# A change to a kernel

A Trainium2 kernel in raw Bass. Each change is traced through the code before it is run; then its result is given, and at the end why.

## The inputs

From the reference program:

~~~python
kernel_name = 'mk_conv_preact_d2_conv_nchw256_75f7cd'
~~~

The reference program's inputs, by name, type and shape:

~~~text
x: float32 [4, 256, 64, 64]
L0_conv_Wq: float32 [32, 256]
L0_conv_bq: float32 [32]
L0_conv_Wk: float32 [32, 256]
L0_conv_bk: float32 [32]
L0_conv_Wv: float32 [256, 256]
L0_conv_bv: float32 [256]
L0_conv_gamma: float32 [1]
L1_conv_w1: float32 [32, 256]
L1_conv_b1: float32 [32]
L1_conv_g1: float32 [32]
L1_conv_be1: float32 [32]
L1_conv_m1: float32 [32]
L1_conv_v1: float32 [32]
L1_conv_w2: float32 [256, 528]
L1_conv_b2: float32 [256]
L1_conv_g2: float32 [256]
L1_conv_be2: float32 [256]
L1_conv_m2: float32 [256]
L1_conv_v2: float32 [256]
~~~

## The kernel

This version passes the check below. Parts that the changes do not touch are left out, as marked.

~~~python
from contextlib import ExitStack
import concourse.bass as bass
from concourse import mybir
B, C, HW = 4, 256, 4096
CK = C // 8
MID = 32
PAIRS = MID * (MID + 1) // 2
P = 128
CH = 512
NCH = HW // CH
NT = HW // P
QT = CH // P
# ... lines 13 to 24 left out
KEPT_STEPS = (1, 3, 5, 7)
KEPT = len(KEPT_STEPS)
# ... lines 27 to 39 left out
STEPS = NCH * NT
# ... lines 41 to 43 left out
def build(nc, x, wq, wk, wv, w1, w2, vec, ident, gmean, sel, out):
# ... lines 45 to 49 left out
    with ctx:
# ... lines 51 to 63 left out
        hth = sb("hth", [P, NT, C + 1], f16)
        htl = sb("htl", [P, NT, C], f16)
# ... lines 66 to 187 left out
        LASTB = B - 1
        SHARED = NCH * LASTB
# ... lines 190 to 209 left out
        def slot_of(job):
# ... lines 211 to 215 left out
            return (VORD.index(c) if kind == "v" else c) % RING
# ... lines 217 to 267 left out
        ALL = B * NT * NCH
        TILES = B * NT
# ... lines 270 to 283 left out
        def count_of(tile, r):
            return KEPT * (tile - FIRST_TILE) + r
        def casts_until(m):
            return sum(k % KEPT not in HIGH_BY_ACT for k in range(m + 1))
        def kept_step(m):
            return NCH * (FIRST_TILE + m // KEPT) + KEPT_STEPS[m % KEPT]
        def landed(m):
            return kt_in[m % KT_RING], 16 * (m // KT_RING + 1)
        def is_kept_tile(tile):
            return FIRST_TILE <= tile < TILES
# ... lines 294 to 308 left out
        def _(sp):
# ... lines 310 to 330 left out
            def spread_high(b, c, e):
                sp.wait_ge(qk_hi, qk_made(b, c))
                at, to = slice((c + e) * CH, (c + e + 1) * CH), keys_at(b * NCH + c + e)
                q, k = slice(64 * e, 64 * e + 32), slice(64 * e + 32, 64 * e + 64)
                sp.dma_start(fst[0:32, b % 2, at], qkh0[q]).then_inc(fg_in[0], 16)
                sp.dma_start(fst[32:64, b % 2, at], qkh0[q]).then_inc(fg_in[0], 16)
                sp.dma_start(gst[0:32, to], qkh0[k]).then_inc(fg_in[0], 16)
                sp.dma_start(gst[64:96, to], qkh0[k]).then_inc(fg_in[0], 16)
            def spread_low(b, c):
                sp.wait_ge(qk_lo, qk_made(b, c))
                for e in range(2):
                    at, to = slice((c + e) * CH, (c + e + 1) * CH), keys_at(b * NCH + c + e)
                    q, k = slice(64 * e, 64 * e + 32), slice(64 * e + 32, 64 * e + 64)
                    sp.dma_start(fst[64:96, b % 2, at], qkl0[q]).then_inc(fg_in[0], 16)
                    sp.dma_start(gst[32:64, to], qkl0[k]).then_inc(fg_in[0], 16)
            def y_to_dram(n):
                sp.wait_ge(y_ok, y_made(n))
                sp.dma_start(turned.rearrange("e r n -> (e r) n"), yb0[:]).then_inc(yd_in, 16)
            def rotate_first(n):
                if n:
                    sp.wait_ge(ql_ok, 5 * n)
                sp.wait_ge(yd_in, 16 * (n // 2 + 1))
                for i in ((0, 1) if n % 2 else (1,)):
                    sp.dma_start(yb0[2 * MID * i:2 * MID * (i + 1)], turned[n % 2]).then_inc(rot_in, 16)
                for r in range(3):
                    sp.dma_start(rt0[32 * r:32 * r + 32, 4], turned[n % 2, TURNS:TURNS + 32]).then_inc(rot_in, 16)
            def rotate_groups(n):
                first = n % 2 * 2 * MID * CH
                for k in range(4):
                    sp.dma_start(rt0[32 * k:32 * k + 32, 0:4],
                                 bass.AP(turned, first + k * CH, [[CH, 32], [4 * CH, 4], [1, CH]])).then_inc(rot_in, 16)
            def turn(tile, r):
                m = count_of(tile, r)
                sp.wait_ge(kl_ok, m + 1)
                if m >= KT_RING:
                    sp.wait_ge(p_free, kept_step(m - KT_RING) + 1)
                sp.dma_start_transpose(kt[:, m % KT_RING],
                                       kb[:, m % KB_RING].rearrange("p e n -> p (e n)")).then_inc(kt_in[m % KT_RING], 16)
            def store(n, h):
                b, c = divmod(n, NCH)
                if n == B * NCH - 1 and h:
                    sp.wait_ge(res_dve, 1)
                else:
                    sp.wait_ge(res_ok, 2 * n + h + 1)
                sp.dma_start(ov[b, :, h, c * CH:(c + 1) * CH],
                             z_half(n, h)).then_inc(og_free if n < SHARED else og_last[set_of(n)], 16)
            for dst, src in ((vs[:], vec), (wqn, wq), (wkn, wk), (idn[:], ident), (gm[:], gmean)):
                sp.dma_start(dst, src).then_inc(w_in, 16)
            for c in range(2):
                load(0, c)
            sp.dma_start(wvn, wv).then_inc(wv_in, 16)
            for c in range(2, NCH):
                load(0, c)
            sp.dma_start(w1n, w1).then_inc(w1_in, 16)
            sp.dma_start(w2n, w2).then_inc(w1_in, 16)
            sp.wait_ge(fc_ok, 1)
            sp.dma_start(fst[96:P, 1], fst[96:P, 0]).then_inc(fc_in, 16)
            for c in range(NCH):
                load(1, c)
            for c in range(NCH):
                spread(c)
            for b in range(B):
                passing = iter([use for use in THROUGH if use[1] == b + 1])
                for J in range(NCH):
                    n = (b - 1) * NCH + J
                    nxt = b < LASTB and 3 <= J <= 6
                    odd, even = b and n % 2, b and n % 2 == 0
                    for t in range(NT):
# ... lines 399 to 431 stand in the diff
                        sp.dma_start(selh, sel).then_inc(sel_in, 16)
            for n in (SHARED - 2, SHARED - 1):
                for h in range(H2):
                    store(n, h)
            for c in range(NCH):
                for h in range(H2):
                    store(SHARED + c, h)
            sp.wait_ge(og_free, 16 * 2 * SHARED)
            for par in range(2):
                sp.wait_ge(og_last[par], 16 * NCH)
        @block.vector
        def _(dve):
            V = nc.vector
            s = Steps(dve, set_dve)
            g = Steps(dve, gn_dve)
            def col(k, n=1, p=P):
                return sc[0:p, k:k + n]
            def vc(k, n=1, p=P):
                return vs[0:p, k:k + n]
            carried = [0]
            def carry_wait():
                carried[0] = (carried[0] + 1) % 16
                V.memset(spare[:, carried[0]:carried[0] + 1], 0.0)
            counted = [0]
            def first_stats():
                c, h = divmod(counted[0], H2)
                counted[0] += 1
                if h == 0:
                    dve.wait_ge(x_in[0][c], 16)
                ins = V.bn_stats(bst[0][:, h, c], xb[0][:, h, c * CH:(c + 1) * CH])
                if counted[0] == H2 * NCH:
                    ins.then_inc(st_ok[0], 1)
            def over_stats(ins):
                ins.then_inc(set_dve, 1)
                s.n += 1
                if counted[0] < H2 * NCH:
                    first_stats()
                dve.wait_ge(set_dve, s.n)
            def magnitude(o, v, least, step=s):
                step(V.scalar_tensor_tensor(o, v, -1.0, v, ALU.mult, ALU.max))
                step(V.tensor_scalar(o, o, least, None, ALU.add))
            def moments(layer, n):
                if layer == 0 and n:
                    dve.wait_ge(xt_free, n * NCH)
                else:
                    dve.wait_ge(st_ok[layer], n + 1)
                carry_wait()
                for h in range(H2):
                    last = V.bn_aggr(bag[layer][:, h], bst[layer][:, h].rearrange("p c k -> p (c k)"))
                g(last)
                V.tensor_copy(gin[layer][:, :, 0], bag[layer][:, :, 0])
                g(V.tensor_tensor(gmq[layer][:], bag[layer][:, :, 0], bag[layer][:, :, 0], ALU.mult))
                V.tensor_tensor(gin[layer][:, :, 1], bag[layer][:, :, 1], gmq[layer][:], ALU.add).then_inc(gn_in, 1)
            filled = [0, 0, 0]
            def full(par):
                filled[par] += 1
                dve.wait_ge(t_mm[par], filled[par])
            def variance(layer, par):
                gs, gq, gv = gsb[layer], gmq[layer], gve[layer]
                full(par)
                V.tensor_copy(gs[:].rearrange("p h k -> p (h k)"), tps[par][:, 0:4]).then_inc(t_free[par], 1)
                dve.wait_ge(t_free[par], filled[par])
                g(V.tensor_tensor(gq[:], gs[:, :, 0], gs[:, :, 0], ALU.mult))
                g(V.tensor_tensor(gv[:], gs[:, :, 1], gq[:], ALU.subtract))
                V.tensor_scalar(gv[:], gv[:], 0.0, GN_EPS, ALU.max, ALU.add).then_inc(gn_var, 1)
            def bias(k, layer):
                dve.wait_ge(gn_pow, k + 1)
                V.scalar_tensor_tensor(nbias[layer][:], gsb[layer][:, :, 0], -1.0, rstd[layer][:], ALU.mult,
# ... lines 500 to 666 left out
            def step_piece(u):
                if u + AHEAD < ALL:
                    tile, place = divmod(u + AHEAD, NCH)
                    par, r = piece_bank(u + AHEAD), place - (NCH - KEPT)
                    if r < 0 or not is_kept_tile(tile):
# ... lines 672 to 679 left out
            def tile_max(tile):
# ... lines 681 to 689 left out
                if is_kept_tile(tile):
                    dve.wait_ge(nm_ok, tile + 1)
                    if is_kept_tile(tile - 2):
                        dve.wait_ge(kp_ok, count_of(tile - 1, 0))
                    V.tensor_scalar(kbias[:, at], nm[:, at], mw[:, 6:7], esc[:], ALU.add, ALU.mult).then_inc(kbias_ok, 1)
            def kept_high(tile, r):
                m = count_of(tile, r)
                if r in HIGH_BY_ACT:
                    return
                dve.wait_ge(kp_ok, m + 1)
                if m >= KB_RING:
                    dve.wait_ge(*landed(m - KB_RING))
                V.tensor_copy(kb[:, m % KB_RING, 0], ks[:, m % KS_RING]).then_inc(kc_ok, 1)
# ... lines 703 to 734 left out
            def product(n, grp):
                rows = rows_of(grp)
                dve.wait_ge(sel_mm, 5 * (n - SHARED) + grp + 1)
                V.tensor_tensor(product_at(n, grp), yb[set_of(n)][0:rows, :], product_at(n, grp),
                                ALU.mult).then_inc(pb_dve, 1)
# ... lines 740 to 744 left out
                        dve.wait_ge(z_mm, 2 * (before(n) + 1))
                    V.scalar_tensor_tensor(ql[k][:, grp], qh[k][:, grp], -LO, product_at(n, grp), ALU.mult,
                                           ALU.add).then_inc(ql_ok, 1)
                else:
                    V.scalar_tensor_tensor(qh[k][64:96, 4], qh[k][64:96, 4], -LO, product_at(n, 4)[64:96, :],
                                           ALU.mult,
                                           ALU.add).then_inc(ql_ok, 1)
            def project():
                early = iter([(t, c, i % 2) for i, (t, c) in enumerate(EARLY)])
                done = 0
                for part in ORDER:
                    if part[0] == "x" and ("first", 0, part[1]) not in BY_ACT:
                        normed(("first", 0, part[1]))
                    if part == ("x", 1):
                        s(V.tensor_scalar(vout[:], col(K_RV, 2), vc(V_GAMMA), None, ALU.mult))
                        s(V.tensor_scalar(gbv[:], vc(V_BV, 2), vc(V_GAMMA), None, ALU.mult))
                        mark["gbv"] = s.n
                        s(V.tensor_copy(idh[:], idn[:]))
                        mark["half"] = s.n
                    if part[0] == "qk":
                        qk_low(0, part[1], sps[part[1] % 2])
                    if part[0] == "v":
                        c, k = part[1:]
                        value_low(0, 2 * c + k, c * QT + 2 * k, h_bank(c, k))
                    if part[0] == "max":
                        for _ in range(part[1]):
                            piece_max(*next(early))
                            done += 1
                            if done == 2 * NCH:
                                tile_max(0)
                                tile_max(1)
            def values(b):
                G = b * NCH
                step_piece(G * NT - 1)
                invert(QT * G - 1)
                for f in range(2 * NCH):
                    value_low(b, f, VORD[f // 2] * QT + f % 2 * 2, value_bank(f))
                    if f in (1, 3, 5, 7):
                        normed(("v", b, VORD[RING + f // 2]))
                    if f == 2:
                        finish(G - 1, 0, 1)
                    if f == 4:
                        finish(G - 1, 1, 1)
                    if f in (5, 6):
                        second_stats(G - 1, f - 5, 1)
                    if f == 9:
                        moments(1, b - 1)
                    if f == 11:
                        low_part(G * NT)
                    if f == 13:
                        variance(1, 1)
                    if f == 15:
                        bias(second_norm(b - 1), 1)
            def attend(b):
                if b == 0:
                    low_part(0)
                for J in range(NCH):
                    G = b * NCH + J
                    n = (b - 1) * NCH + J
                    nxt = b < LASTB and 3 <= J <= 6
                    for t in range(NT):
                        u = G * NT + t
                        tile, s8 = u // NCH, u % NCH
                        if u and (t or J):
                            step_piece(u - 1)
                        if u in LOWERED and LOWERED[u] < (b + 1) * STEPS:
                            low_part(LOWERED[u])
                        if s8 == 1 and (t > 1 or J):
# ... lines 813 to 822 stand in the diff
                            product_low(n - 1, (3, 4, 7, 10, 12).index(t))
                        if J and t in (6, 8):
                            finish(G - 1, (t - 6) // 2, 1)
                        if J and t in (7, 11):
                            second_stats(G - 1, (t - 7) // 4, 1)
                        if b and t in (13, 18)[:len(NORMED[J])]:
                            if J == 0 and t == 13:
                                dve.wait_ge(gn_ok, second_norm(b - 1) + 1)
                            normed(("second", b - 1, NORMED[J][(13, 18).index(t)]))
                        if nxt and t == 15:
                            normed(("qk", b + 1, 2 * (J - 3) + 1))
                        if nxt and t == 23:
                            qk_low(b + 1, 2 * (J - 3), tps[1])
                        if b < LASTB and J in STATS:
                            for i, at in enumerate(STATS[J]):
                                if t in (at, at + 1):
                                    next_stats(b + 1, 3 * J + i, t - at)
                        if b < LASTB and J == 2:
                            if t == 20:
                                moments(0, b + 1)
                            if t == 22:
                                variance(0, 1)
                            if t == 25:
                                bias(first_norm(b + 1), 0)
                            if t == 27:
                                dve.wait_ge(gn_ok, first_norm(b + 1) + 1)
                        if b < LASTB and 2 <= J <= 5 and t == 27:
                            normed(("qk", b + 1, 2 * (J - 2)))
                        if b < LASTB and J == NCH - 1 and t in (13, 16, 19, 22):
                            normed(("v", b + 1, VORD[(13, 16, 19, 22).index(t)]))
            project()
            weights = second_weights()
            attend(0)
            for b in range(1, B):
                values(b)
                attend(b)
            LG = B * NCH - 1
            invert(TILES - 1)
            for h in range(H2):
                finish(LG, h, h)
            for h in range(H2):
                second_stats(LG, h, h)
            moments(1, LASTB)
            product_low(SHARED - 1, 0)
            variance(1, 0)
            for grp in range(1, 3):
                product_low(SHARED - 1, grp)
            bias(second_norm(LASTB), 1)
            dve.wait_ge(gn_ok, second_norm(LASTB) + 1)
            normed(("second", LASTB, 0))
            for grp in range(3, 5):
                product_low(SHARED - 1, grp)
            normed(("second", LASTB, 1))
            k = set_of(SHARED)
            dve.wait_ge(yh_ok, 1)
            V.tensor_tensor(yst[k], yb[k], yst[k], ALU.subtract).then_inc(yl_ok, 1)
            product(SHARED, 0)
            product(SHARED, 1)
            product_low(SHARED, 0)
            normed(("second", LASTB, 2))
            for grp in range(2, 5):
                product(SHARED, grp)
                product_low(SHARED, grp - 1)
            product_low(SHARED, 4)
            for c in range(NCH - 1):
                n = SHARED + c
                product(n + 1, 0)
                if c + 3 < NCH:
                    normed(("second", LASTB, c + 3))
                for grp in range(1, 5):
                    product(n + 1, grp)
# ... lines 894 to 899 left out
        def _(pool):
# ... lines 901 to 919 left out
            def low(job):
                k = JOB[job]
                pool.wait_ge(xh_ok, k + 1)
                if job in BY_ACT:
                    pool.wait_ge(xa_ok, BY_ACT.index(job) + 1)
                else:
                    pool.wait_ge(xn_ok, BY_DVE[job])
                for h in range(H2):
                    if h and job in SHARED_OUT:
                        halves_low(SHARED + job[2] - 1)
                        pool.wait_ge(xa_ok, len(BY_ACT) + SHARED_OUT.index(job) + 1)
                    last = tt(xl[:, slot_of(job), h], xn[:, k % 2, h], xh[:, slot_of(job), h], ALU.subtract)
                last.then_inc(xl_ok, 1)
            def value_bias(b, J):
                pool.wait_ge(x_in[b % 2][J], 16 * (b // 2 + 1))
                if (b, J) == (0, 0):
                    pool.wait_ge(set_dve, mark["gbv"])
                if b and J == 0:
                    made = "v", b, VORD[NCH - 1]
                    pool.wait_ge(xh_ok, JOB[made] + 1)
                    pool.wait_ge(xn_ok, BY_DVE[made])
                at = slice(J * CH, (J + 1) * CH)
                for h in range(H2):
                    last = nc.gpsimd.tensor_scalar(xb[b % 2][:, h, at], xb[b % 2][:, h, at], 1.0, gbv[:, h:h + 1],
                                                   ALU.mult, ALU.add)
                last.then_inc(bv_ok, 1)
            def kept_low(tile, r):
                m = count_of(tile, r)
                if r in HIGH_BY_ACT:
                    pool.wait_ge(kp_ok, m + 1)
                else:
                    pool.wait_ge(kc_ok, casts_until(m))
                tt(kb[:, m % KB_RING, 1], ks[:, m % KS_RING], kb[:, m % KB_RING, 0], ALU.subtract).then_inc(kl_ok, 1)
            step = Steps(pool, m_pool)
            def split_max(tile):
                pool.wait_ge(nm_ok, tile + 1)
                if tile:
                    pool.wait_ge(m_mm, tile)
                step(tt(r3[:], nm[:, tile % 2:tile % 2 + 1], mw[:, 6:7], ALU.add))
                step(tt(mrow[:, 96:97], r3[:], mw[:, 3:4], ALU.mult))
                step(tt(r2[:], mrow[:, 96:97], mw[:, 0:1], ALU.mult))
                step(tt(r1[:], r3[:], r2[:], ALU.subtract))
                step(tt(mrow[:, 97:98], r1[:], mw[:, 4:5], ALU.mult))
                step(tt(r2[:], mrow[:, 97:98], mw[:, 1:2], ALU.mult))
                step(tt(r3[:], r1[:], r2[:], ALU.subtract))
                tt(mrow[:, 98:99], r3[:], mw[:, 5:6], ALU.mult).then_inc(m_rows, 1)
            def product(n, grp):
                rows = rows_of(grp)
                pool.wait_ge(rot_in, turns_made(n))
                tt(rt0[0:rows, grp], rt0[0:rows, grp], yb0[0:rows, :], ALU.mult).then_inc(pb_ok, 1)
            def residual(n, h):
                b, c = divmod(n, NCH)
                pool.wait_ge(z_ok, 2 * n + h + 1)
                o = z_half(n, h)
                tt(o, o, xb[b % 2][:, h, c * CH:(c + 1) * CH], ALU.add).then_inc(res_ok, 1)
            power(0, 0)
            for c in range(NCH):
                low(("first", 0, c))
            for tile in range(2):
                split_max(tile)
            for b in range(B):
                if b:
                    for c in VORD[RING:]:
                        low(("v", b, c))
                    power(second_norm(b - 1), 1)
                for J in range(NCH):
                    G, n = b * NCH + J, (b - 1) * NCH + J
                    for t in range(NT):
                        tile = QT * G + t // NCH + 1
                        if (b, J, t) == (0, 1, 0):
                            pool.wait_ge(set_dve, mark["variances"])
                            tt(sc[:, K_W:K_W + 3], sc[:, K_W:K_W + 3], exps[:, 0:3], ALU.pow).then_inc(set_pool, 1)
                        if (b, J, t) == (0, 2, 20):
# ... lines 993 to 1001 stand in the diff
                            residual(n - 2, 1)
                        if t == 7 and b < LASTB and 3 <= J <= 6:
                            low(("qk", b + 1, 2 * (J - 3)))
                        if t == 9:
                            value_bias(b, J)
                        if b and t in (14, 19)[:len(NORMED[J])]:
                            low(("second", b - 1, NORMED[J][(14, 19).index(t)]))
                        if t == 16 and b < LASTB and 3 <= J <= 6:
                            low(("qk", b + 1, 2 * (J - 3) + 1))
                        if t in (14, 17, 20, 23) and b < LASTB and J == NCH - 1:
                            low(("v", b + 1, VORD[(14, 17, 20, 23).index(t)]))
                        if t == 20 and b and 1 <= n < SHARED - 1:
# ... lines 1014 to 1023 stand in the diff
            for c in range(2):
                low(("second", LASTB, c))
            for n in (SHARED - 2, SHARED - 1):
                for h in range(H2):
                    residual(n, h)
                if n == SHARED - 2:
                    low(("second", LASTB, 2))
            for c in range(NCH):
                if c + 3 < NCH:
                    low(("second", LASTB, c + 3))
                elif c + 2 < NCH:
                    halves_low(SHARED + c + 2)
                for h in range(H2 if c + 1 < NCH else 1):
                    residual(SHARED + c, h)
        @block.scalar
        def _(act):
            A = nc.scalar.activation
            act.wait_ge(set_pool, 1)
            act.wait_ge(set_dve, mark["zeros"])
            act.wait_ge(w_in, 16 * NLOADS)
            A(fst[96:P, 0], gst[96:P, 0:HW], ACT.Identity, bias=vs[96:P, V_FROW:V_FROW + 1]).then_inc(fc_ok, 1)
            act.wait_ge(set_pe, 2)
            A(wqkT[:, 0], acc[0][:, 0:256].rearrange("p (h c) -> p h c", h=2), ACT.Copy).then_inc(set_act, 1)
            act.wait_ge(wv_in, 16)
            act.wait_ge(set_dve, mark["over_v"])
            for h in range(H2):
                last = A(wvn[:, h], wvn[:, h], ACT.Copy, scale=sc[:, K_RW + h:K_RW + h + 1])
            last.then_inc(wv_ok, 1)
            act.wait_ge(set_pe, 3)
            A(wvT[:, 0], acc[2][:].rearrange("p (h c) -> p h c", h=2), ACT.Copy).then_inc(set_act, 1)
            def second_weights(part):
                act.wait_ge(set_pe, 4 + part)
                if part == 0:
                    A(w1T[:, 0], tps[1][:, 0:256].rearrange("p (h c) -> p h c", h=2), ACT.Copy)
                    A(w2r[:], tps[1][0:96, C:2 * C], ACT.Copy).then_inc(set_act, 1)
                else:
                    A(w2T[:, 0, 2 * part - 2:2 * part], tps[1][:].rearrange("p (g c) -> p g c", g=2),
                      ACT.Copy).then_inc(set_act, 1)
            def high(job):
                kind, b, c = job
                layer, k = int(kind == "second"), JOB[job]
                if c == 0:
                    act.wait_ge(gn_ok, (second_norm(b) if layer else first_norm(b)) + 1)
                if kind == "first" or kind != "second" and job not in VISIT:
                    act.wait_ge(x_in[b % 2][c], 16 * (b // 2 + 1))
                if job in VISIT:
                    act.wait_ge(xt_in, 16 * (VISIT[job] + 1))
                if LAST_THERE[job]:
                    kind0, b0, c0 = LAST_THERE[job]
                    if kind0 == "qk":
                        act.wait_ge(qk_mm, qk_made(b0, c0))
                    elif kind0 == "second":
                        act.wait_ge(y_mm, y_made(b0 * NCH + c0))
                    else:
                        act.wait_ge(h_mm, 2 * (b0 * NCH + (c0 if kind0 == "first" else VORD.index(c0)) + 1))
                for h in range(H2):
                    src = xt[:, h] if job in VISIT else xb[b % 2][:, h, c * CH:(c + 1) * CH]
                    last = A(xh[:, slot_of(job), h], src, ACT.Identity, bias=nbias[layer][:, h:h + 1],
                             scale=rstd[layer][:, h:h + 1])
                last.then_inc(xh_ok, 1)
                if job in BY_ACT:
                    act.wait_ge(xl_ok, k - 1)
                    for h in range(H2):
                        last = A(xn[:, k % 2, h], xb[0][:, h, c * CH:(c + 1) * CH], ACT.Identity,
                                 bias=nbias[0][:, h:h + 1], scale=rstd[0][:, h:h + 1])
                    last.then_inc(xa_ok, 1)
            def second_half(job):
# ... lines 1091 to 1114 left out
            def kept_powers(tile, r):
                m = count_of(tile, r)
                act.wait_ge(kbias_ok, tile - FIRST_TILE + 1)
                if r in HIGH_BY_ACT:
                    if m >= KB_RING:
                        act.wait_ge(*landed(m - KB_RING))
                    A(kb[:, m % KB_RING, 0], ks[:, m % KS_RING], ACT.Exp, bias=kbias[:, tile % 2:tile % 2 + 1],
                      scale=esc[:])
                A(ks[:, m % KS_RING], ks[:, m % KS_RING], ACT.Exp, bias=kbias[:, tile % 2:tile % 2 + 1],
                  scale=esc[:]).then_inc(kp_ok, 1)
            def divide(tile):
                act.wait_ge(rinv_ok, tile + 1)
                k = tile % QT
                A(ot[:, k], acc[tile % 2][:, 0:C], ACT.Copy, scale=rinv[:, k:k + 1]).then_inc(ot_act, 1)
            def y_out(n, bank):
                act.wait_ge(y_mm, y_made(n))
                last = n - 1 if n <= SHARED else n - 2
                if 0 <= last and n != SHARED + 1:
                    act.wait_ge(qh_ok, 5 * (last + 1))
                A(yb[set_of(n)], bank[:], ACT.Relu, bias=t1a[:], scale=s1a[:]).then_inc(y_ok, 1)
            def halves_high(n):
                act.wait_ge(y_ok, y_made(n))
                A(yst[set_of(n)], yb[set_of(n)], ACT.Copy,
                  scale=vs[:, V_LOW:V_LOW + 1]).then_inc(yh_ok, 1)
            def product_high(n, grp):
                k, rows = halves_set(n), rows_of(grp)
                if n < SHARED:
                    act.wait_ge(pb_ok, 5 * n + grp + 1)
                else:
                    act.wait_ge(pb_dve, 5 * (n - SHARED) + grp + 1)
                if grp == 0 and before(n) is not None:
                    act.wait_ge(z_mm, 2 * (before(n) + 1))
                if n == SHARED - 1 and grp == 0:
                    act.wait_ge(p_free, B * STEPS)
                A(qh[k][0:rows, grp], product_at(n, grp), ACT.Copy, scale=1.0 / LO).then_inc(qh_ok, 1)
            def z_out(n, h, bank):
                act.wait_ge(z_mm, 2 * n + h + 1)
                if n >= SHARED + 2:
                    act.wait_ge(og_last[set_of(n)], 32 * ((n - SHARED) // 2))
                elif 0 < 2 * n + h <= 2 * SHARED - 4:
                    act.wait_ge(og_free, 16 * (2 * n + h))
                A(z_half(n, h), bank[:], ACT.Relu, bias=t2[:, h:h + 1], scale=sc2[:, h:h + 1]).then_inc(z_ok, 1)
            def project():
                for part in ORDER:
                    if part[0] == "x":
                        high(("first", 0, part[1]))
                    if part[0] == "qk":
                        qk_high(0, part[1], sps[part[1] % 2])
                    if part[0] == "v":
                        c, k = part[1:]
                        value_high(0, 2 * c + k, c * QT + 2 * k, h_bank(c, k))
                    if part[0] == "rows":
                        row_copy(0, sps[0])
            def values(b):
                G = b * NCH
                divide(QT * G - 1)
                if b >= 2:
                    z_out((b - 1) * NCH - 2, 1, tps[1])
                for f in range(2 * NCH):
                    value_high(b, f, VORD[f // 2] * QT + f % 2 * 2, value_bank(f))
                    if f in (1, 3, 5, 7):
                        high(("v", b, VORD[RING + f // 2]))
                    if f == 9:
                        powers(G * NT)
            def attend(b):
                for J in range(NCH):
                    G, n = b * NCH + J, (b - 1) * NCH + J
                    nxt = b < LASTB and 3 <= J <= 6
                    for t in range(NT):
                        u = G * NT + t
# ... lines 1185 to 1196 stand in the diff
                            act.wait_ge(set_act, 5)
# ... lines 1198 to 1204 stand in the diff
                        if b and t in (12, 17)[:len(NORMED[J])]:
# ... lines 1206 to 1216 stand in the diff
                        if b < LASTB and J == NCH - 1 and t in (12, 15, 18, 21):
                            high(("v", b + 1, VORD[(12, 15, 18, 21).index(t)]))
            act.wait_ge(set_dve, mark["scaled_qkv"])
            project()
            attend(0)
            act.wait_ge(set_dve, mark["scales"])
            for b in range(1, B):
                values(b)
                attend(b)
            divide(TILES - 1)
            for grp in range(5):
                product_high(SHARED - 1, grp)
            for h in range(H2):
                z_out(SHARED - 2, h, acc[h])
                high(("second", LASTB, h))
            y_out(SHARED, tps[0])
            halves_high(SHARED)
            high(("second", LASTB, 2))
            z_out(SHARED - 1, 0, acc[2])
            product_high(SHARED, 0)
            product_high(SHARED, 1)
            y_out(SHARED + 1, tps[0])
            halves_high(SHARED + 1)
            product_high(SHARED, 2)
            z_out(SHARED - 1, 1, acc[3])
            second_half(("second", LASTB, 2))
            for grp in range(3, 5):
                product_high(SHARED, grp)
            for c in range(NCH):
                n = SHARED + c
                if c + 3 < NCH:
                    high(("second", LASTB, c + 3))
                if c + 1 < NCH:
                    product_high(n + 1, 0)
                    product_high(n + 1, 1)
                if c + 2 < NCH:
                    y_out(n + 2, tps[0])
                    halves_high(n + 2)
                if c + 1 < NCH:
                    for grp in range(2, 5):
                        product_high(n + 1, grp)
                        if grp == 2 and c + 3 < NCH:
                            second_half(("second", LASTB, c + 3))
                for h in range(H2):
                    z_out(n, h, acc[2 * (c % 2) + h])
        @block.tensor
        def _(pe):
            mm = nc.tensor.matmul
            pe.wait_ge(w_in, 16 * NLOADS)
            pe.wait_ge(set_pool, 1)
            pe.wait_ge(set_dve, mark["bounds"])
            mm(tps[1][:, 0:1], ones[0:CK, :], sc[0:CK, K_PR:K_PR + 1], start=True, stop=True).then_inc(set_pe, 1)
            tr = nc.tensor.transpose
            pe.wait_ge(set_dve, mark["scaled_qk"])
            for i in range(H2):
                last = tr(acc[0][:, i * P:(i + 1) * P], wqn[:, i * P:(i + 1) * P], idn[:])
            last.then_inc(set_pe, 1)
            pe.wait_ge(wv_ok, 1)
            for i in range(H2):
                at = slice(i * P, (i + 1) * P)
                for o in range(H2):
                    last = tr(acc[2][:, i * C + o * P:i * C + (o + 1) * P], wvn[:, o, at], idn[:])
            last.then_inc(set_pe, 1)
            freed = [0, 0, 0]
            def free(par):
                if freed[par]:
                    pe.wait_ge(t_free[par], freed[par])
            def fill(ins, par):
# ... lines 1285 to 1320 left out
            def piece(tile, c, par):
                free(par)
                fill(mm(pbank[par][:], gst[0:96, key_tile(tile)], fst[0:96, tile // NT % 2, c * CH:(c + 1) * CH],
                        start=True, stop=True), par)
            def step_piece(u):
                if u + AHEAD < ALL:
                    tile, place = divmod(u + AHEAD, NCH)
                    c = PIECES[place]
                    if tile >= NT and tile % NT == 0:
                        pe.wait_ge(fg_in[0], spreads(tile // NT, c))
                    piece(tile, c, piece_bank(u + AHEAD))
            def scores(u):
# ... lines 1333 to 1337 left out
                for q in range(QT):
                    at = c * CH + q * P
                    last = mm(sps[v % 2][:, q * P:(q + 1) * P], fst[:, tile // NT % 2, at:at + P],
# ... lines 1341 to 1459 left out
            def attend(b):
                for J in range(NCH):
                    G, n = b * NCH + J, (b - 1) * NCH + J
                    nxt = b < LASTB and 3 <= J <= 6
                    for t in range(NT):
                        u = G * NT + t
                        tile, s8 = u // NCH, u % NCH
                        bank, c = acc[tile % 2], CHUNK_AT[s8]
# ... lines 1468 to 1481 left out
                        if kept(u):
                            m = count_of(tile, KEPT_STEPS.index(s8))
# ... lines 1484 to 1490 left out
                        if s8 == 0 and t == 0 and J == 0 and b:
                            pe.wait_ge(h_lo, 2 * G + 12)
                        elif s8 == 0 and tile >= 2:
                            pe.wait_ge(ot_act, tile - 1)
                        for q in range(QT):
                            mm(bank[:, 0:C + 1], high[:, q], hth[:, c * QT + q], start=(s8 == 0 and q == 0), stop=False)
# ... lines 1497 to 1504 left out
                        for q in range(QT):
                            last = mm(bank[:, 0:C + 1], low[:, q], hth[:, c * QT + q], start=False,
                                      stop=(s8 == NCH - 1 and q == QT - 1))
                        last.then_inc(p_free, 1)
                        if s8 == 2 and tile + 1 < TILES:
                            rows(tile + 1, acc[2])
                        if b == 0 and (J, t) in ((1, 18), (1, 21), (2, 9)):
                            free(1)
                            second_weights(((1, 18), (1, 21), (2, 9)).index((J, t)))
# ... lines 1514 to 1527 left out
                        if nxt and t == 21:
# ... lines 1529 to 1539 left out
                        if b and 1 <= n < SHARED - 1 and t == 30:
# ... lines 1541 to 1543 left out
                            if nxt:
# ... lines 1545 to 1667 left out
~~~

## The check

Each version is built for the chip and then run in the instruction-level simulator with its race detector on. The run must end, and the outputs must be finite and agree with the reference within bounds. A version can fail by a data race, a semaphore race, a deadlock, NaN or inf, wrong values, a read of memory that it has not written, or a refusal by the build. The simulator fills memory that was never written with NaN and refuses most reads of bytes that still belong to an earlier tile. The race detector takes semaphore waits and drains, with what follows from them, as order. Queue order serves between TensorE's matmuls and transposes, except in the row-tile case below; on another engine it does not order a compute instruction's write after an earlier compute instruction's read, whatever the distance. It also counts as data races, when nothing orders them, two engines on one PSUM bank and 32-partition quadrant, reads included; two matmuls from different row tiles of one tiling mode into one bank and quadrant; and two Pool instructions in which different Q7 cores both read or both write the same 16 partitions, the cores being counted from each operand's start partition. A wait on an engine's compute instruction covers its earlier compute instructions. Most reads of SBUF or PSUM bytes last written under another tensor's name are refused, padding included.

## Change 1, to the kernel above

~~~diff
--- before.py
+++ after.py
@@ -399,33 +399,31 @@
                         tile = QT * (b * NCH + J) + t // NCH
                         if b in (1, 2) and (J, t) in PASSES:
                             pass_through(*next(passing))
-                        if t % NCH in (3, 5, 7) and is_kept_tile(tile + 1):
-                            turn(tile + 1, (3, 5, 7).index(t % NCH))
+                        if t % NCH in (2, 4, 6) and is_kept_tile(tile + 1):
+                            turn(tile + 1, t % NCH // 2 - 1)
                         if t % NCH == 1 and is_kept_tile(tile):
-                            turn(tile, 3)
-                        if t == 0 and b < LASTB and J in (5, 7):
-                            spread_low(b + 1, 2 * (J - 4))
+                            turn(tile, KEPT - 1)
                         if t == 4 and b and n >= 2:
                             store(n - 2, 1)
                             if (n - 2) // NCH + 2 < B:
                                 load((n - 2) // NCH + 2, (n - 2) % NCH)
                         if odd and t == 14:
                             rotate_first(n)
-                        if odd and t == 16:
+                        if odd and t == 17:
                             rotate_groups(n)
                         if t == 22 and b and 1 <= n < SHARED - 1:
                             store(n - 1, 0)
                         if even and t == (21 if J else 25):
                             y_to_dram(n)
-                        if even and t == (24 if J else 27):
+                        if even and t == (23 if J else 27):
                             rotate_first(n)
-                        if even and t == (26 if J else 28):
+                        if even and t == (25 if J else 29):
                             rotate_groups(n)
-                        if nxt and t == (28 if J % 2 == 0 else 24):
+                        if nxt and t == (23 if J % 2 else 27):
                             spread_high(b + 1, 2 * (J - 3), 0)
-                        if nxt and t == (30 if J % 2 == 0 else 26):
+                        if nxt and t == (25 if J % 2 else 29):
                             spread_high(b + 1, 2 * (J - 3), 1)
-                        if nxt and J % 2 and t == 28:
+                        if nxt and t == (27 if J % 2 else 31):
                             spread_low(b + 1, 2 * (J - 3))
                     if b == LASTB and J == 1:
                         sp.wait_ge(p_free, LASTB * STEPS + 1)
@@ -813,10 +811,8 @@
                             invert(tile - 1)
                         if s8 == 6 and tile + 2 < TILES:
                             tile_max(tile + 2)
-                        if s8 == 4 and is_kept_tile(tile + 1):
-                            kept_high(tile + 1, 1)
-                        if s8 == 0 and is_kept_tile(tile):
-                            kept_high(tile, 3)
+                        if s8 in (3, 7) and is_kept_tile(tile + 1):
+                            kept_high(tile + 1, s8 // 2)
                         if b == 0 and (J, t) in SECOND:
                             next(weights)
                         if b and n >= 1 and t in (3, 4, 7, 10, 12):
@@ -993,9 +989,9 @@
                             pool.wait_ge(set_dve, mark["square"])
                             tt(sc[:, K_AA:K_AA + 1], sc[:, K_A2:K_A2 + 1], exps[:, 3:4], ALU.pow).then_inc(set_pool, 1)
                         if t % NCH == 0 and is_kept_tile(tile - 1):
-                            kept_low(tile - 1, 3)
-                        if t % NCH in (2, 4, 6) and is_kept_tile(tile):
-                            kept_low(tile, (2, 4, 6).index(t % NCH))
+                            kept_low(tile - 1, KEPT - 1)
+                        if t % NCH in (1, 3, 5) and is_kept_tile(tile):
+                            kept_low(tile, t % NCH // 2)
                         if t % NCH == 7 and tile + 1 < TILES:
                             split_max(tile + 1)
                         if t == 2 and b and n >= 2:
@@ -1014,10 +1010,10 @@
                             residual(n - 1, 0)
                         if t == 23 and b < LASTB and J == 2:
                             power(first_norm(b + 1), 0)
-                        if b and n and n % 2 and t in (0, 1, 3):
-                            product(n - 1, (0, 1, 3).index(t) + 2)
-                        if b and n % 2 == 0 and t >= 30:
-                            product(n, t - 30)
+                        if b and n % 2 and t in (0, 1, 3, 4):
+                            product(n - 1, (0, 1, 3, 4).index(t) + 1)
+                        if b and n % 2 == 0 and t == 31:
+                            product(n, 0)
                         if b and n % 2 and t >= 27:
                             product(n, t - 27)
             power(second_norm(LASTB), 1)
@@ -1185,12 +1181,16 @@
                         tile, s8 = u // NCH, u % NCH
                         if (b == 0 or J or t) and not kept(u):
                             powers(u)
-                        if s8 % 2 and is_kept_tile(tile + 1):
-                            kept_powers(tile + 1, s8 // 2)
-                        if s8 == 3 and (t > 3 or J):
+                        if s8 == 4 and (t > 4 or J):
                             divide(tile - 1)
-                        if s8 == 4 and tile + 1 < TILES:
+                        if s8 == 6 and tile + 1 < TILES:
                             row_copy(tile + 1, acc[2])
+                        if s8 in (2, 4, 6) and is_kept_tile(tile + 1):
+                            kept_powers(tile + 1, s8 // 2 - 1)
+                        if s8 == 0 and (t or J) and is_kept_tile(tile):
+                            kept_powers(tile, KEPT - 1)
+                        if (J, t) == (NCH - 1, NT - 1) and b < LASTB:
+                            kept_powers(tile + 1, KEPT - 1)
                         if b == 0 and (J, t) in ((1, 20), (1, 23), (2, 11)):
                             second_weights(((1, 20), (1, 23), (2, 11)).index((J, t)))
                         if b == 0 and (J, t) == (2, 13):
@@ -1198,7 +1198,7 @@
                             A(w2T[:, 2], w2T[:, 0], ACT.Copy, scale=1.0 / LO)
                         if b == 0 and (J, t) == (2, 15):
                             A(w2r[64:96, :], w2r[64:96, :], ACT.Copy, scale=1.0 / LO).then_inc(set_act, 1)
-                        if b and J and n >= 2 and t == 2:
+                        if b and J and n >= 2 and t == 4:
                             z_out(n - 2, 1, tps[1])
                         if b and n >= 1 and t in (3, 4, 6, 7, 8):
                             product_high(n - 1, (3, 4, 6, 7, 8).index(t))
@@ -1206,11 +1206,11 @@
                             high(("second", b - 1, NORMED[J][(12, 17).index(t)]))
                         if nxt and t == 14:
                             high(("qk", b + 1, 2 * (J - 3) + 1))
-                        if b and 1 <= n < SHARED - 1 and t == 16:
+                        if b and 1 <= n < SHARED - 1 and t == 18:
                             z_out(n - 1, 0, tps[1])
-                        if b and J % 2 == 0 and t == (20 if J else 24):
+                        if b and J % 2 == 0 and t == (22 if J else 26):
                             y_out(n, tps[1])
-                        if nxt and t == 23:
+                        if nxt and t == 25:
                             qk_high(b + 1, 2 * (J - 3), tps[1])
                         if b < LASTB and 2 <= J <= 5 and t == 27:
                             high(("qk", b + 1, 2 * (J - 2)))
~~~

### Trace

1. The diff, hunk by hunk.
 - SP: `turn(tile+1, 0..2)` moves from steps 3, 5, 7 to 2, 4, 6, and r = 3 stays at step 1. `rotate_first`, `rotate_groups`, `spread_high` and `spread_low` shift by a few steps. Touched: kt_in, rot_in, fg_in[0], `kt`, `rt0`, `yb0`, `gst`, `fst`.
 - DVE: `kept_high(tile+1, s8 // 2)` at s8 = 3 and 7 (was 4, then 0 of the tile itself). Touched: kp_ok, kc_ok, `kb`, `ks`.
 - Pool: `kept_low` at 1, 3, 5 and 0. `product` for even n goes from (30, 31 | 0, 1, 3) to (31 | 0, 1, 3, 4). Touched: kl_ok, pb_ok.
 - ACT: `divide` 3 to 4, `row_copy` 4 to 6, `kept_powers` from odd steps to 2, 4, 6 and 0, with a special call at the end of a batch. `z_out`, `y_out` and `qk_high` move two steps later. Touched: kp_ok, ot_act, z_ok, y_ok, `acc[2]`, `tps[1]`.

2. Does every (tile, r) still occur once and in order on each engine?
 - ACT, tile T+1: `s8 // 2 - 1` gives 0, 1, 2 at steps 2, 4, 6 of T. Then r = 3 comes at step 0 of T+1.
 - The condition `(t or J)` drops the call at J = 0, t = 0. The line `(J, t) == (NCH - 1, NT - 1) and b < LASTB` supplies it one step earlier. For b = 0 that is tile+1 = 32, and for b = 2 it is 96.
 - This special call has no `is_kept_tile` guard, so it needs FIRST_TILE at most 32. FIRST_TILE is in the lines left out, so this is not settled here.
 - DVE: `s8 // 2` gives 1 and 3. This covers what the old code covered, and `if r in HIGH_BY_ACT: return` treats both as before.
 - Pool: `t % NCH // 2` on 1, 3, 5 gives 0, 1, 2, and KEPT-1 = 3 comes at 0.
 - SP: 2, 4, 6 give 0, 1, 2, then 3 at step 1. The kp_ok, kl_ok and kt_in sequences are unchanged.

3. Can DVE now wait ahead of ACT for ever? At T.3 it waits for kp_ok of r = 1, posted by ACT at T.4. At T.7 it waits for r = 3, posted at (T+1).0.
 - ACT at T.4 runs `powers`, then `divide(tile-1)`, then `kept_powers`. `divide` needs rinv_ok from `invert(tile - 1)`, which DVE ran at s8 = 1. kbias_ok for T+1 came from `tile_max(tile + 2)` in the previous tile.
 - `powers` needs scores from TensorE, and the waits of `scores` are left out. DVE runs `low_part(0)` before its loop, and `low_part(G*NT)` inside `values`. This suggests that `LOWERED[u]` names a later step, so DVE already leads ACT by about one step.
 - At the batch end, DVE step 31 waits for r = 3 and ACT posts it at its own step 31. No cycle is visible.

4. Does the `ks` ring block? A piece for T+2 is written by DVE during T, because `tile_max(tile + 2)` stands at T.6 and needs them all.
 - The writes of tile T+2 must reuse entries that Pool has finished. KS_RING and the reuse wait are left out.
 - r = 0 of T+1 is finished at ACT T.2 and Pool T.1, and r = 3 of tile T at step T.0. With eight entries nothing is tight. Five or six also leave the needed ACT step at or before T.6. The old `kept_high` of r = 3, at s8 = 0 of T+1, had already ruled out four.

5. Do the `kb` entries remain protected? ACT's r = 0 and r = 2 writes keep `act.wait_ge(*landed(m - KB_RING))`, and `kept_high` keeps the same wait.
 - `turn` still waits for `kl_ok, m + 1`, and for p_free before it rewrites `kt`. These order the accesses by count, so moving the calls removes no order.
 - The transposes stay on the SP queue alone. The Trainium skill's page on DMA warns of corruption only between different transposing streams, and none is added.

6. Is Pool held in a cycle by `z_out` at ACT t = 4? Pool at t = 2 runs `residual(n-2, 1)`, which waits for that z_ok.
 - ACT before it, n odd: t = 3 runs `product_high(n-1, 0)`, which needs the product from Pool t = 31 of the last J. Then t = 4 runs `z_out` before `product_high(n-1, 1)`, whose product Pool made at t = 0.
 - The later groups: Pool t = 1, 3, 4 make grp 2, 3, 4, and ACT reads them at 6, 7, 8. So `z_out` needs nothing from Pool after its t = 2.
 - For n even the five products of n-1 were made at t = 27 to 31.
 - The indexes `(0, 1, 3, 4).index(t) + 1` give 1 to 4 after grp 0, so pb_ok stays `5 * n + grp + 1`. This closes.

7. The z and store chain. `z_out(n-1, 0)` at t = 18 waits for og_free 16·(2(n-1)), which needs `store(n-2, 1)`, issued at SP t = 4. That store needs `residual(n-2, 1)`, released by ACT t = 4. Pool's residual at t = 20 and SP's store at t = 22 follow. This is consistent.

8. The y and rotation chain, J even and not 0: ACT `y_out` at 22, SP `y_to_dram` at 21, `rotate_first` 23, `rotate_groups` 25, Pool grp 0 at 31. For J = 0 these are 26, 25, 27, 29, 31.
 - `rotate_first` keeps `ql_ok, 5 * n` and the yd_in wait, so writes into `yb0` and `rt0` follow all reads by the products. `product` keeps `rot_in, turns_made(n)`. The order of the rot_in increments is unchanged.

9. DVE `qk_low` at t = 23 now stands before ACT `qk_high` at t = 25. Does ACT need DVE past step 23?
 - ACT t = 24 needs `powers` and `kept_powers(tile, 3)`, and its kbias is old. At t = 25 in a kept tile `kept(u)` skips `powers`.
 - The score for step 24 must already be on TensorE's queue by its step 23 or so. That line is not printed. The same lead is needed for DVE's own `low_part`, so the stretch looks coverable, though this is the tightest place.
 - TensorE at t = 21 writes qk into `tps[1]` after `y_out`, now at ACT 22. ACT 22 needs the score of step 22 and the rows made at step 18. The bank waits are left out.

10. Spreads. The sequence on fg_in[0] is the same: high 0, low 0, high 2, low 2, and so on. `spread_low` at t = 31 of an even J replaces t = 0 of the next J, between the turns at t = 30 and t = 1.
 - It waits for `qk_lo, qk_made(b, c)`, given by DVE t = 23. SP at t = 23 of an odd J waits for ACT t = 25. The `turn` at 22 is already issued, and nothing that ACT meets up to 25 needs a later turn.

11. `row_copy` at step 6 reads `acc[2]`, written by `rows(tile + 1, acc[2])` at TensorE step 2. Scores of T+1 begin after it. `ot_act, tile - 1` at s8 = 0 needs only `divide` of T-2, so `divide` at step 4 is in time.

12. Weighing: no wait count is altered, and every sequence on a semaphore is kept. The possible failure is a deadlock at `qk_low`/`qk_high` or at `kept_high`, on TensorE waits not printed. The riskiest new access is `kept_high(tile + 1, 3)` at s8 = 7, closed by `dve.wait_ge(kp_ok, m + 1)` with the special ACT call at the batch end. The forecast is a pass.

Verdict before the run: it passes the check (chance of passing: 73 in 100).

### Result

The version passed the check. It also gave the right result on a Trainium2 chip.

## Why change 1 passed

A near version deadlocked:

~~~text
DeadlockException: Deadlock detected!
simulate(): machine quiescent with 8 timeline(s) still parked — deadlock:
  Core 0: ACT waits for DVE, DVE waits for ACT.
  Core 0: ACT is stuck at I-14872 (Activation, kernel.py:1124): rinv_ok (Sem172) is 31 and must be >= 32. DVE I-4219 (Reciprocal, kernel.py:708) would add 1, but comes 3 instructions after I-4214, where DVE is stuck; 96 more instructions would add to it.
  Core 0: DVE is stuck at I-4214 (EventSemaphore, just before kernel.py:700): kp_ok (Sem165) is 123 and must be >= 124. ACT I-14926 (Activation, kernel.py:1119) would add 1, but comes 32 instructions after I-14872, where ACT is stuck; 380 more instructions would add to it.
[cut]
~~~

From that version to this one:

~~~diff
--- before.py
+++ after.py
@@ -1188,6 +1188,8 @@
                         if s8 in (2, 4, 6) and is_kept_tile(tile + 1):
                             kept_powers(tile + 1, s8 // 2 - 1)
-                        if s8 == 0 and is_kept_tile(tile):
+                        if s8 == 0 and (t or J) and is_kept_tile(tile):
                             kept_powers(tile, KEPT - 1)
+                        if (J, t) == (NCH - 1, NT - 1) and b < LASTB:
+                            kept_powers(tile + 1, KEPT - 1)
                         if b == 0 and (J, t) in ((1, 20), (1, 23), (2, 11)):
                             second_weights(((1, 20), (1, 23), (2, 11)).index((J, t)))
~~~

The batch boundary was the easiest place to break. DVE now runs `kept_high(tile + 1, s8 // 2)` at s8 = 7, so in the last step of a batch it waits for r = 3 of the next batch's first tile. ACT posts that r at step 0 of its own tile, which in a new batch would come only after `values(b)`. `values` opens on ACT with `divide(QT * G - 1)`, whose `rinv_ok` comes from `invert(QT * G - 1)`, and DVE runs that only after leaving `attend`.

The near version lacked `if (J, t) == (NCH - 1, NT - 1) and b < LASTB:`, and its message shows this cycle. ACT needs `rinv_ok` 32, which is `divide(31)` in `values(1)`. DVE needs `kp_ok` 124, so m = 123 = 4 · 30 + 3: r = 3 of tile 32, with FIRST_TILE inferred as 2. The Reciprocal comes 3 instructions after DVE's wait; the posting Activation comes 32 after ACT's.

The added call posts r = 3 within `attend`, before `divide`, and `(t or J)` keeps it from running twice. The rule comes from the code: each queue is in order, so a wait must not stand ahead of the instruction that its poster needs. This version also gave the right result on the chip.

The trace in hindsight. Steps 2 and 3 decided it: they found the special call and that DVE step 31 is met by "ACT posts it at its own step 31". Step 12 named that access and its protection. The trace did not follow the cycle that the call prevents, through `divide(QT * G - 1)` and `invert(QT * G - 1)`.

Steps 3, 4, 9 and 11 rested partly on left-out lines or guesses: LOWERED, KS_RING, the score waits and the bank waits. The pass settles that none of them blocks this version. The open doubt on FIRST_TILE in step 2 is settled too: 124 = 4 · (32 − 2) + 3 + 1 gives 2, below 32.

To carry over. When a wait on one engine is moved earlier across a loop boundary, check whether its poster first runs code between the loops that needs the waiting engine, as `divide` at the head of `values` does here.
